# A change to a kernel

A Trainium2 kernel in raw Bass. Each change is traced through the code before it is run; then its result is given, and at the end why.

## The inputs

From the reference program:

~~~python
kernel_name = 'mk_gps_d1_gnn_r8_e2f42a'
~~~

The reference program's inputs, by name, type and shape:

~~~text
x: float32 [6250, 256]
src: int32 [200000]
dst: int32 [200000]
L0_gnn_W0: float32 [256, 256]
L0_gnn_b0: float32 [256]
L0_gnn_g0: float32 [256]
L0_gnn_beta0: float32 [256]
L0_gnn_W1: float32 [256, 256]
L0_gnn_b1: float32 [256]
L0_gnn_g1: float32 [256]
L0_gnn_beta1: float32 [256]
L0_mix_w_qkv: float32 [1536, 256]
L0_mix_w_out: float32 [256, 512]
L0_mix_b_out: float32 [256]
L0_ffn_Wr: float32 [256, 8]
L0_ffn_br: float32 [8]
L0_ffn_W1: float32 [8, 256, 512]
L0_ffn_b1: float32 [8, 512]
L0_ffn_W2: float32 [8, 512, 256]
L0_ffn_b2: float32 [8, 256]
L0_ffn_gamma: float32 [256]
L0_ffn_beta: float32 [256]
~~~

## The kernel

This version passes the check below. Parts that the changes do not touch are left out, as marked.

~~~python
from contextlib import ExitStack
import concourse.bass as bass
from concourse import mybir
F32 = mybir.dt.float32
F16 = mybir.dt.float16
I32 = mybir.dt.int32
I16 = mybir.dt.int16
U16 = mybir.dt.uint16
ALU = mybir.AluOpType
ACT = mybir.ActivationFunctionType
AX = mybir.AxisListType
P = 128
N = 6250
E = 200000
D = 256
DC = D // P
NT = 50
LAST = N // P
BLK = LAST + 1
NB = BLK + 1
EC = 1568
PAD_NODE = BLK * P
NCH = 1616
TW = 1632
GB = 8
SB = 16
SEGS = (64, 160, 576, 768)
SC = max(SEGS)
HB = NB // 2
NP = NT // 2
AW = D + 1
RW = 2 * D + 2
HEADS, DH = 8, 64
PAIRS = HEADS // 2
INNER = HEADS * DH
NE, F = 8, 512
FJ = 2 * F // P
EPS = 1e-5
X_SCALE = 2048.0
CAP = float(-(-N * 5 // (4 * NE)))
assert (E + (NB - 1) * (P - 1)) // P <= NCH and NCH % (2 * GB) == 0 and EC % (2 * SB) == 0
assert E <= P * EC and (E + (NB - 1) * (P - 1)) // P + -(-(P * EC - E) // P) <= TW
assert sum(SEGS) == EC and all(c % (2 * SB) == 0 for c in SEGS)
class Chain:
    def __init__(self, eng, sem):
        self.eng, self.sem, self.n, self.at = eng, sem, 0, 0
    def link(self, ins):
        ins.then_inc(self.sem, 1)
        self.n += 1
        self.eng.wait_ge(self.sem, self.at + self.n)
        if not isinstance(self.at, int):
            self.eng.nop(nofuse=True)
    def loop(self, count, links, body):
        first = self.n
        with self.eng.Fori(0, count) as i:
            self.at = i * links
            body(i)
            assert self.n - first == links, self.n - first
        self.at, self.n = 0, first + count * links
def pairs(eng, body):
    for p in range(2):
        body(p, p)
    with eng.Fori(1, (NP - 3) // 2) as i:
        for b in range(2):
            body(i * 2 + b, b)
    for p in range(NP - 3, NP):
        body(p, p % 2)
def gps_layer(nc, x, src, dst, w0, b0, g0, be0, w1, b1, g1, be1, wq, wkv, wo, bo,
              wr, br, fw1, fb1, fw2, fb2, ga, be, out):
    ctx = ExitStack()
    with ctx:
        def sb(name, shape, dt=F32):
            return ctx.enter_context(nc.sbuf_tensor(name, shape, dt))
        def sem(name):
            return ctx.enter_context(nc.semaphore(name))
        sorted_edges = nc.dram_tensor("sorted_edges", [P * TW, 1], I32, kind="Internal").ap()
        table = [nc.dram_tensor(f"table{n}", [NT * P, 2 * D], F16, kind="Internal").ap() for n in range(2)]
        xs = sb("xs", [P, NT * D])
        xn = sb("xn", [P, NT * D])
# ... lines 80 to 92 left out
        small = sb("small", [P, 320])
# ... lines 94 to 102 left out
        unscale_c = sb("unscale_c", [P, 2])
        fsc = sb("ffn_scales", [P, 8])
        aggi = agg[:, :].bitcast(I32)
        aggh = agg[:, :].bitcast(F16)
        e_src, e_dst = aggi[:, 0:EC], aggi[:, EC:2 * EC]
        e_pos, e_addr = agg[:, 2 * EC:3 * EC], aggi[:, 2 * EC:3 * EC]
        e_val = e_src
        e_blk = aggh[:, 6 * EC:7 * EC]
        e_mask = aggh[:, 7 * EC:8 * EC]
        e_scan = agg[:, 4 * EC:4 * EC + SC]
        m0 = 4 * EC + SC
        wkv_s = agg[:, m0:m0 + 2048]
        wq_s = agg[:, m0 + 2048:m0 + 3072]
        wo_s = agg[:, m0 + 3072:m0 + 4096]
        kv = agg[:, m0 + 4096:m0 + 5120]
        assert m0 + 5120 <= NT * AW
        ringf = ring[:, :, :, :].rearrange("p a b c -> p (a b c)").bitcast(F32)
        kv_sq = ringf[:, 0:1024]
        m_s = ringf[:, 1024:2048]
        dots_s = ringf[:, 2048:2560]
        zeros = ringf[:, 2560:3072]
        e_zero = ringf[:, 3072:3072 + SC // 2].bitcast(F16)
        e_sign = kv.bitcast(F16)[:, 0:EC]
        tri = ringf[:, 3456:3584]
        g_s = big[:, 0:512]
        gw = [big[:, 512:1024], big[:, 1024:1536]]
        gvec = [(big[:, 1536:1792], big[:, 1792:2048]), (big[:, 2048:2304], big[:, 2304:2560])]
        fw1_in, fw2_in = ringf[:, 0:2048], ringf[:, 2048:4096]
        w1p = big[:, 0:2048].bitcast(F16).rearrange("p (h c) -> p h c", h=2)
        w2p = big[:, 2048:4096].bitcast(F16).rearrange("p (h c) -> p h c", h=2)
        xfp = aggh.rearrange("p (t c) -> p t c", c=2 * AW)
        hid = [edst[:, n * 512:(n + 1) * 512].bitcast(F32) for n in range(2)]
        hp = ringf[:, 0:2048].bitcast(F16).rearrange("p (s h c) -> p s h c", s=4, h=2)
        fw_all = agg[:, 4 * EC + SC:4 * EC + SC + 4096]
        brow = [big[:, 2560:2816], big[:, 2816:3072]]
        b2two = xT[:, :, :].rearrange("p a b -> p (a b)")
        borow, b2row = big[0:1, 3072:3328], b2two[:, 0:D]
        stage = [big[:, 3328:3840], big[:, 0:512]]
        xTp = [xT[:, :, :].rearrange("p a b -> p (a b)"), ringf[:, 0:2 * D]]
        sel_f = sel[:, :, :, :].rearrange("p a b c -> p (a b c)").bitcast(F32)
        gab, beb = sel_f[:, 0:D], sel_f[:, D:2 * D]
        cnt = small[:, 0:NB]
        iota_b = small[:, 50:100]
        base = small[:, 100:150]
        nhalf = small[:, 150:200]
# ... lines 148 to 155 left out
        mean_s = ringf[:, 0:D]
        bank = [ctx.enter_context(nc.psum_tensor(f"bank{n}", [P, 512], F32)) for n in range(8)]
        def split(b):
            return sel[:, b, :, :].rearrange("p k c -> p (k c)").rearrange("p (t h d) -> p t h d", t=2, h=2)
        def two(ap):
            return ap.rearrange("p (t d) -> p t d", t=2)
        def both(ap):
            return ap.unsqueeze(1).to_broadcast([P, 2, D])
        def tile(buf, t, n=1):
            return buf[:, bass.ds(t * D, n * D)]
        s_edges, s_w, s_wmix, s_tabinit = sem("edges_in"), sem("weights_in"), sem("mix_weights_in"), sem("table_init")
        s_x = [sem(f"x_in{n}") for n in range(5)]
        s_const = sem("constants")
        s_pre = sem("pool_steps")
        s_cnt, s_tot, s_tot2, s_blkc, s_blkp = (sem("counts_ready"), sem("totals_ready"), sem("ends_column"),
                                                sem("chunk_compare"), sem("chunk_blocks"))
        s_endc, s_blkm = sem("block_ends"), sem("chunk_blocks_product")
        s_ci, s_sc = sem("chunk_iota"), sem("table_scales")
        s_rank = sem("segment_ranked")
        s_cin, s_sgn = sem("count_inputs"), sem("sign_sums")
        s_sidx = sem("scatter_indices")
        s_scat = [sem("scatter_even"), sem("scatter_odd")]
        s_back, s_tab = sem("sorted_back"), [[sem(f"table{l}_{p}_written") for p in ("even", "odd")] for l in range(2)]
        s_dve = sem("dve_chain")
        s_act = sem("act_chain")
        block = ctx.enter_context(nc.Block())
        s_sq1, s_rs1, s_nrm = sem("ln1_var"), sem("ln1_std"), sem("ln1_done")
        s_hi = [sem("table0_high"), sem("table1_high")]
        s_lo = [sem("table0_low"), sem("table1_low")]
        s_wc = sem("kv_weights_centred")
        s_mst, s_mtp, s_mxT, s_kvp, s_kvc, s_kvq, s_kvr, s_kvs, s_kn, s_dots = (
            sem("mix_staged"), sem("mix_transposed"), sem("mix_xT"), sem("kv_product"), sem("kv_copied"), sem("kv_squares"),
            sem("kv_var"), sem("kv_std"), sem("k_scaled"), sem("dots_added"))
        s_dd, s_mp, s_mc, s_gp, s_gc = (sem("dots_diag"), sem("m_product"), sem("m_copied"),
                                        sem("g_product"), sem("g_copied"))
        s_ost = sem("mixout_staged")
        s_otp, s_oxT, s_op, s_oa = sem("mixout_transposed"), sem("mixout_xT"), sem("mixout_product"), sem("mixout_added")
# ... lines 193 to 225 left out
        FN_GROUPS = LAST // 4
        assert LAST % 4 == 0
        @block.sync
        def _(sp):
            sp.dma_start(e_src, src).then_inc(s_edges, 16)
            sp.dma_start(e_dst, dst).then_inc(s_edges, 16)
            for n in range(5):
                w = NT // 5 * P
# ... lines 234 to 238 left out
            for l, (w, g, b, r) in enumerate(((w0, g0, be0, b0), (w1, g1, be1, b1))):
                sp.dma_start(gw[l].rearrange("p (c e) -> p c e", c=DC), w.rearrange("(c p) e -> p c e", p=P)).then_inc(s_w, 16)
                sp.dma_start(gvec[l][0], g.to_broadcast([P, D])).then_inc(s_w, 16)
                sp.dma_start(gvec[l][1], b.to_broadcast([P, D])).then_inc(s_w, 16)
                sp.dma_start(brow[l], r.to_broadcast([P, D])).then_inc(s_w, 16)
            sp.dma_start(borow, bo).then_inc(s_w, 16)
            sp.dma_start(wr_s[:, :].rearrange("p (c e) -> p c e", c=DC), wr.rearrange("(c p) e -> p c e", p=P)).then_inc(s_w, 16)
            sp.dma_start(br_s[:, :], br).then_inc(s_w, 16)
            def write_pair(l, p, b):
                sp.wait_ge(s_lo[l], p + 1)
                sp.dma_start(table[l][bass.ds(p * 2 * P, 2 * P), :].rearrange("(t p) c -> p t c", p=P),
                             sel[:, b, :, :].rearrange("p k c -> p (k c)").rearrange("p (t c) -> p t c", t=2)).then_inc(s_tab[l][b], 16)
            def write_table(l):
                with sp.Fori(0, NP // 2) as i:
                    for b in range(2):
                        write_pair(l, i * 2 + b, b)
                write_pair(l, NP - 1, 0)
            write_table(0)
            for n in range(4):
                if n == 0:
                    sp.wait_ge(s_oa, NP)
                else:
                    sp.wait_ge(s_wred, n)
# ... lines 262 to 271 left out
            for b in range(2):
                sp.wait_ge(s_scat[b], EC // 2 * 16)
            sp.dma_start(edst[:, :], sorted_edges.rearrange("(p c) o -> p (c o)", p=P)).then_inc(s_back, 16)
            write_table(1)
            sp.wait_ge(s_added[1], NCH + 4)
            sp.dma_start(gab, ga.to_broadcast([P, D])).then_inc(s_fvec, 16)
            sp.dma_start(beb, be.to_broadcast([P, D])).then_inc(s_fvec, 16)
            sp.wait_ge(s_pick, 1)
            _, chosen = nc.values_load_multi_w_load_instructions(small[0:1, 64:66].bitcast(I32), engines=(mybir.EngineType.SP,),
                                                                 min_val=0, max_val=NE - 1)
            for k, v in enumerate(chosen):
                sp.dma_start(fw1_in[:, k * 1024:(k + 1) * 1024].rearrange("p (c f) -> p c f", c=DC),
                             fw1[bass.ds(v, 1), :, :].rearrange("o (c p) f -> p (o c) f", p=P)).then_inc(s_fw1, 16)
                sp.dma_start(small[:, 80 + 4 * k:84 + 4 * k], fb1[bass.ds(v, 1), :, :].rearrange("o p c -> p (o c)")).then_inc(s_fw1, 16)
            for k, v in enumerate(chosen):
                sp.dma_start(fw2_in[:, k * 1024:(k + 1) * 1024].rearrange("p (c f) -> p c f", c=F // P),
                             fw2[bass.ds(v, 1), :, :].rearrange("o (c p) f -> p (o c) f", p=P)).then_inc(s_fw2, 16)
                sp.dma_start(b2two[:, k * D:(k + 1) * D], fb2[bass.ds(v, 1), :].to_broadcast([P, D])).then_inc(s_fw2, 16)
            with sp.Fori(0, FN_GROUPS) as g:
                sp.wait_ge(s_out, g + 1)
                sp.dma_start(out[bass.ds(g * 4 * P, 4 * P), :].rearrange("(t p) d -> p t d", p=P),
                             tile(xn, g * 4, 4).rearrange("p (t d) -> p t d", d=D)).then_inc(s_fdma, 16)
            sp.wait_ge(s_out, FN_GROUPS + 1)
            sp.dma_start(out[LAST * P:LAST * P + P, :], xn[:, LAST * D:LAST * D + D]).then_inc(s_fdma, 16)
            sp.wait_ge(s_fdma, 16 * (FN_GROUPS + 1))
        @block.gpsimd
        def _(pool):
            ch = Chain(pool, s_pre)
            pool.memset(small[:, :], 0.0).then_inc(s_const, 1)
            pool.wait_ge(s_const, 1)
            pool.iota(iota_b, [[1, NB]], base=0, channel_multiplier=0, allow_small_or_imprecise_dtypes=True).then_inc(s_const, 1)
            pool.memset(ones[:, :], 1.0).then_inc(s_const, 1)
            pool.iota(iota_p[:, :], [[1, P]], base=0, channel_multiplier=0, allow_small_or_imprecise_dtypes=True).then_inc(s_const, 1)
            ch.link(pool.memset(tri, 1.0))
            ch.link(pool.memset(ident[:, :], 0.0))
            ch.link(pool.memset(valid[:, :], 1.0))
            pool.affine_select(out=tri, in_=tri, compare_op=ALU.is_gt, fill=0.0, base=0,
                               pattern=[[1, P]], channel_multiplier=-1).then_inc(s_const, 1)
            pool.affine_select(out=ident[:, :], in_=ident[:, :], compare_op=ALU.not_equal, fill=1.0, base=0,
                               pattern=[[-1, P]], channel_multiplier=1).then_inc(s_const, 1)
            pool.affine_select(out=valid[:, :], in_=valid[:, :], compare_op=ALU.is_ge, fill=0.0, base=N - LAST * P - 1,
                               pattern=[[0, 1]], channel_multiplier=-1).then_inc(s_const, 1)
            pool.memset(eps_c[:, :], EPS).then_inc(s_const, 1)
            ch.link(pool.iota(edst[:, :], [[0, TW // 48], [1, 48]], base=0, channel_multiplier=48))
            ch.link(pool.tensor_scalar(edst[:, :], edst[:, :], 256.0, 128.0, op0=ALU.mult, op1=ALU.add))
            pool.dma_start(sorted_edges.rearrange("(p c) o -> p (c o)", p=P), edst[:, :]).then_inc(s_tabinit, 16)
            pool.iota(e_cmp, [[1, TW]], base=0, channel_multiplier=0, allow_small_or_imprecise_dtypes=True).then_inc(s_ci, 1)
            pool.wait_ge(s_tabinit, 16)
            def scatters(i, v):
                for b in range(2):
                    col = (i * 2 + b) * SB
                    if v:
                        pool.wait_ge(s_scat[b], i * (SB * 16))
                        pool.nop(nofuse=True)
                    pool.tensor_copy(idx_ring[:, b, :], e_addr[:, bass.ds(col, SB)]).then_inc(s_sidx, 1)
                    pool.tensor_copy(val_ring[:, b, :], e_val[:, bass.ds(col, SB)]).then_inc(s_sidx, 1)
                    pool.wait_ge(s_sidx, i * 4 + 2 * b + 2)
                    pool.nop(nofuse=True)
# ... lines 330 to 333 left out
            for n, cols in enumerate(SEGS):
                pool.wait_ge(s_rank, n + 1)
                if n == 0:
                    scatters(0, False)
# ... lines 338 to 342 left out
            for l in range(2):
                for b in range(2):
                    pool.wait_ge(s_tab[l][b], (NP + 1 - b) // 2 * 16)
                with pool.Fori(0, NCH // (2 * GB)) as i:
                    for b in range(2):
                        pool.wait_ge(s_gidx[l], i * 2 + b + 1)
                        pool.nop(nofuse=True)
                        for k in range(GB):
                            pool.indirect_dma_start(ring[:, b, k, 0:2 * D], None, table[l],
                                                    bass.IndirectOffsetOnAxis(ap=idx_ring[:, b, k:k + 1], axis=0)).then_inc(s_gath[l][b], 16)
                if l == 0:
                    pool.wait_ge(s_z[0], NP)
                    pool.memset(agg[:, :], 0.0).then_inc(s_zero, 1)
                with pool.Fori(0, NP) as p:
# ... lines 357 to 360 left out
            def xf_stage(p, b):
                pool.wait_ge(s_xf, p + 1)
                if not isinstance(p, int) or p >= 2:
                    pool.wait_ge(s_ft, p - 1)
                pool.nop(nofuse=True)
                pool.tensor_copy(stage[b], tile(xn, p * 2, 2)).then_inc(s_xc, 1)
            pairs(pool, xf_stage)
            pool.wait_ge(s_fvec, 32)
            with pool.Fori(0, NP) as p:
                pool.tensor_tensor(two(tile(xs, p * 2, 2)), two(tile(xs, p * 2, 2)), both(beb), op=ALU.add).then_inc(s_resb, 1)
            pool.wait_ge(s_xc, NP)
            pool.wait_ge(s_b2, 1)
            with pool.Fori(0, NP) as p:
                pool.tensor_tensor(two(tile(xn, p * 2, 2)), two(tile(xn, p * 2, 2)), both(b2row), op=ALU.add).then_inc(s_xfb, 1)
        @block.scalar
        def _(act):
            ch = Chain(act, s_act)
            act.wait_ge(s_const, 8)
            act.wait_ge(s_cin, 1)
            with act.Fori(0, (NB - HB) // 5) as i:
                for k in range(5):
                    b = i * 5 + k + HB
                    act.activation(e_sign, e_blk, ACT.Sign, bias=nhalf[:, bass.ds(b, 1)],
                                   accum_out=small[:, bass.ds(b + 200, 1)]).then_inc(s_act, 1)
                    act.wait_ge(s_act, i * 5 + k + 1)
                    act.nop(nofuse=True)
            act.sem_inc(s_sgn, 1)
            act.wait_ge(s_sq1, 1)
            act.activation(rstd[:, :], var_all, ACT.Sqrt, bias=eps_c[:, :]).then_inc(s_rs1, 1)
            def table_high(l, p, b):
                if not isinstance(p, int) or p >= 2:
                    act.wait_ge(s_tab[l][b], (p - b) * 8)
                    act.nop(nofuse=True)
                act.activation(split(b)[:, :, 0, :], two(tile(xn, p * 2, 2)), ACT.Copy,
                               scale=scale_c[:, l:l + 1]).then_inc(s_hi[l], 1)
            def first_high(p, b):
                act.wait_ge(s_nrm, p + 1)
                act.nop(nofuse=True)
                table_high(0, p, b)
            act.wait_ge(s_sc, 1)
            pairs(act, first_high)
            with act.Fori(0, NT) as t:
                act.activation(stage[0][:, 0:D], tile(xn, t), ACT.Copy).then_inc(s_mst, 1)
                act.wait_ge(s_mtp, t + 1)
                act.nop(nofuse=True)
# ... lines 406 to 408 left out
                act.activation(kv[:, 0:512], bank[0][:, :], ACT.Copy)
                act.activation(kv[:, 512:1024], bank[1][:, :], ACT.Copy).then_inc(s_kvc, 1)
                act.wait_ge(s_kvc, t + 1)
                act.nop(nofuse=True)
                act.activation(kv_sq, kv, ACT.Square).then_inc(s_kvq, 1)
                act.wait_ge(s_kvr, t + 1)
                act.nop(nofuse=True)
# ... lines 416 to 422 left out
            def mixout(p, b):
                act.activation(stage[0], tile(xn, p * 2, 2), ACT.Copy).then_inc(s_ost, 1)
                act.wait_ge(s_otp, p + 1)
                act.nop(nofuse=True)
                act.activation(xTp[b], bank[4 + b][:, :], ACT.Copy).then_inc(s_oxT, 1)
            pairs(act, mixout)
            for l in range(2):
                with act.Fori(0, NCH // (2 * GB)) as i:
                    for b in range(2):
                        act.wait_ge(s_chunk[l], (i * 2 + b + 1) * GB)
                        act.nop(nofuse=True)
                        act.activation(idx_ring[:, b, 0:GB], edst[:, bass.ds((i * 2 + b) * GB, GB)], ACT.Copy).then_inc(s_gidx[l], 1)
                def zT(p, b):
                    act.wait_ge(s_zt[l], p + 1)
                    if not isinstance(p, int) or p >= 2:
                        act.wait_ge(s_h[l], p - 1)
                    act.nop(nofuse=True)
                    act.activation(xTp[b], bank[4 + b][:, :], ACT.Copy).then_inc(s_zc[l], 1)
                pairs(act, zT)
                act.wait_ge(s_var[l], 1)
                act.activation(rstd[:, :], var_all, ACT.Sqrt, bias=eps_c[:, :]).then_inc(s_std[l], 1)
                def silu(p, b):
                    act.wait_ge(s_gb[l], p + 1)
                    act.nop(nofuse=True)
                    act.activation(tile(xn, p * 2, 2), tile(xn, p * 2, 2), ACT.Silu).then_inc(s_y[l], 1)
                    if l == 0:
                        act.wait_ge(s_y[0], p + 1)
                        act.nop(nofuse=True)
                        table_high(1, p, b)
                act.wait_ge(s_sc, 2)
                pairs(act, silu)
            act.wait_ge(s_var[2], 1)
            act.activation(rstd[:, :], var_all, ACT.Sqrt, bias=eps_c[:, :]).then_inc(s_std[2], 1)
            def xfT(p, b):
                act.wait_ge(s_ft, p + 1)
                act.nop(nofuse=True)
                act.activation(xfp[:, bass.ds(p * 2, 2), 0:D], two(bank[4 + b][:, :]), ACT.Copy, scale=X_SCALE).then_inc(s_fc, 1)
            pairs(act, xfT)
            for n in range(3):
# ... lines 462 to 471 left out
            def gelus(g, nt, before):
                w = nt * P
                for j in range(FJ):
# ... lines 475 to 479 left out
                    act.activation(hid[j % 2][:, 0:w], bank[4 + j % 4][:, 0:w], ACT.Gelu,
                                   bias=small[:, 80 + j:81 + j], scale=fsc[:, 3:4]).then_inc(s_gelu, 1)
                    act.wait_ge(s_gelu, n + 1)
                    if j == 3 and (not isinstance(g, int) or g > 0):
# ... lines 484 to 490 left out
            def std(g):
                act.wait_ge(s_fvar, g + 1)
                act.nop(nofuse=True)
                act.activation(small[:, 24:28], small[:, 20:24], ACT.Sqrt, bias=eps_c[:, :]).then_inc(s_fstd, 1)
            gelus(0, 4, False)
            with act.Fori(1, FN_GROUPS) as g:
# ... lines 497 to 500 left out
        def _(pe):
# ... lines 502 to 505 left out
            mm(bank[1][:, 0:NB], ones[:, :], cnt, start=True, stop=True)
            mm(bank[2][0:NB, 0:1], cnt, ones[:, 0:1], start=True, stop=True).then_inc(s_tot, 1)
            pe.wait_ge(s_tot2, 1)
            mm(bank[3][0:BLK, 0:1], tri[0:BLK, 0:BLK], small[0:BLK, 301:302], start=True, stop=False)
# ... lines 510 to 549 left out
            def transposes(stage_b, out_bank):
                for q in range(2 * DC):
                    m = pe.transpose(out_bank[:, q * P:(q + 1) * P], stage_b[:, q * P:(q + 1) * P], ident[:, :])
                return m
            def mixout(p, b):
                pe.wait_ge(s_ost, p + 1)
                transposes(stage[0], bank[4 + b]).then_inc(s_otp, 1)
                pe.wait_ge(s_oxT, p + 1)
                if not isinstance(p, int) or p >= 2:
                    pe.wait_ge(s_oa, p - 1)
                for q in range(2):
                    for c in range(DC):
                        mm(bank[b][:, q * D:(q + 1) * D], xTp[b][:, (q * DC + c) * P:(q * DC + c + 1) * P],
                           g_s[:, c * D:(c + 1) * D], start=c == 0, stop=False)
                    m = mm(bank[b][:, q * D:(q + 1) * D], ones[0:1, :], borow, start=False, stop=True)
                m.then_inc(s_op, 1)
            pairs(pe, mixout)
            pe.wait_ge(s_wred, 5)
            pe.wait_ge(s_oa, NP)
            for n in range(3):
                m = mm(bank[6][0:1, n * P:(n + 1) * P], small[:, 44 + n:45 + n], ident[:, :], start=True, stop=True)
# ... lines 571 to 573 left out
            for l in range(2):
# ... lines 575 to 577 left out
                if l == 0:
                    pe.wait_ge(s_oa, NP)
                with pe.Fori(0, NCH // (2 * GB)) as i:
                    for b in range(2):
# ... lines 582 to 589 left out
                def z_transposes(p, b):
                    pe.wait_ge(s_z[l], p + 1)
                    transposes(stage[b], bank[4 + b]).then_inc(s_zt[l], 1)
                def product(p, b):
                    if not isinstance(p, int) or p + 1 < NP:
                        z_transposes(p + 1, 1 - b)
                    pe.wait_ge(s_zc[l], p + 1)
                    if not isinstance(p, int) or p >= 2:
                        pe.wait_ge(s_hc[l], p - 1)
                    for q in range(2):
                        for c in range(DC):
                            m = mm(bank[6 + b][:, q * D:(q + 1) * D], xTp[b][:, (q * DC + c) * P:(q * DC + c + 1) * P],
                                   gw[l][:, c * D:(c + 1) * D], start=c == 0, stop=c == DC - 1)
                    m.then_inc(s_h[l], 1)
# ... lines 604 to 623 left out
            PARTS = ((0, 0), (0, 1), (1, 0))
            pe.wait_ge(s_w1l, 2)
            pe.wait_ge(s_fl, NP)
            def ups(g, j, nt):
                k, jj = j // 4, j % 4
                n = g * FJ + j
                if not isinstance(g, int) or n >= 4:
                    pe.wait_ge(s_gelu, n - 3)
                for c in range(DC):
                    w = k * 1024 + c * 512 + jj * P
                    for a, b in PARTS:
                        m = mm(bank[4 + j % 4][:, 0:nt * P], w1p[:, a, w:w + P],
                               xfp[:, bass.ds(g * 4, nt), b * D + c * P:b * D + (c + 1) * P],
                               start=c == a == b == 0, stop=c == DC - 1 and a == 1)
                m.then_inc(s_up, 1)
# ... lines 639 to 652 left out
            def experts(g, nt, after):
                for j in range(FJ):
                    if j + 2 < FJ:
                        ups(g, j + 2, nt)
                    elif after:
                        ups(g + 1, j + 2 - FJ, after)
                    downs(g, j, nt)
            ups(0, 0, 4)
            ups(0, 1, 4)
            experts(0, 4, 4)
            with pe.Fori(1, FN_GROUPS - 1) as g:
                experts(g, 4, 4)
            experts(FN_GROUPS - 1, 4, 1)
            experts(FN_GROUPS, 1, 0)
        @block.vector
        def _(dve):
            ch = Chain(dve, s_dve)
            link = ch.link
            dve.wait_ge(s_const, 8)
            dve.wait_ge(s_edges, 32)
            link(dve.tensor_scalar(e_addr, e_src, 7, None, op0=ALU.arith_shift_right))
            link(dve.tensor_copy(e_blk, e_addr))
            link(dve.tensor_scalar(e_src, e_src, P - 1, None, op0=ALU.bitwise_and))
            link(dve.scalar_tensor_tensor(e_val, e_dst, 256.0, e_src, op0=ALU.mult, op1=ALU.add))
            link(dve.memset(e_zero, 0.0))
            link(dve.tensor_scalar(nhalf, iota_b, -1.0, 0.5, op0=ALU.mult, op1=ALU.add))
            dve.sem_inc(s_cin, 1)
            def count(i):
                for k in range(5):
                    b = i * 5 + k
                    link(dve.tensor_scalar(e_mask, e_blk, iota_b[:, bass.ds(b, 1)], 0.0, op0=ALU.is_equal, op1=ALU.add,
                                           accum_out=cnt[:, bass.ds(b, 1)]))
            ch.loop(HB // 5, 5, count)
            link(dve.memset(small[:, NB + 200:NB + 201], -float(EC)))
            dve.wait_ge(s_sgn, 1)
            link(dve.tensor_tensor(cnt[:, HB:NB], small[:, HB + 200:NB + 200], small[:, HB + 201:NB + 201], op=ALU.subtract))
            dve.tensor_scalar(cnt[:, HB:NB], cnt[:, HB:NB], 0.5, None, op0=ALU.mult).then_inc(s_cnt, 1)
            dve.wait_ge(s_tot, 1)
            link(dve.tensor_scalar(tmpi, bank[1][:, 0:NB], float(P - 1), None, op0=ALU.add))
            link(dve.tensor_scalar(tmpi, tmpi, 7, None, op0=ALU.arith_shift_right))
            link(dve.tensor_copy(tmp, tmpi))
            link(dve.tensor_tensor_scan(cend, tmp, e_zero[:, 0:NB], 0.0, op0=ALU.add, op1=ALU.add))
            link(dve.tensor_sub(tmp, cend, tmp))
            link(dve.scalar_tensor_tensor(base, tmp, float(P), bank[0][:, 0:NB], op0=ALU.mult, op1=ALU.add))
            link(dve.tensor_scalar(base, base, -1.0, None, op0=ALU.add))
            link(dve.tensor_scalar(tmpi[0:NB, 0:1], bank[2][0:NB, 0:1], float(P - 1), None, op0=ALU.add))
            link(dve.tensor_scalar(tmpi[0:NB, 0:1], tmpi[0:NB, 0:1], 7, None, op0=ALU.arith_shift_right))
            dve.tensor_copy(small[0:NB, 301:302], tmpi[0:NB, 0:1]).then_inc(s_tot2, 1)
            for n, width in enumerate(SEGS):
                cols = slice(sum(SEGS[:n]), sum(SEGS[:n + 1]))
                scan = e_scan[:, 0:width]
                mask = e_mask[:, 0:width]
                def rank(i):
                    for k in range(5):
                        b = i * 5 + k
                        link(dve.tensor_scalar(mask, e_blk[:, cols], iota_b[:, bass.ds(b, 1)], None, op0=ALU.is_equal))
                        link(dve.tensor_tensor_scan(scan, mask, e_zero[:, 0:width], base[:, bass.ds(b, 1)], op0=ALU.add, op1=ALU.add))
                        dve.tensor_copy(base[:, bass.ds(b, 1)], scan[:, width - 1:width])
                        link(dve.copy_predicated(e_pos[:, cols], mask.bitcast(U16), scan))
                ch.loop(NB // 5, 15, rank)
                ip = e_addr[:, cols]
                link(dve.tensor_copy(ip, e_pos[:, cols]))
                link(dve.tensor_scalar(scan.bitcast(I32), ip, 7, None, op0=ALU.arith_shift_right))
                link(dve.tensor_scalar(ip, ip, P - 1, None, op0=ALU.bitwise_and))
                dve.scalar_tensor_tensor(ip, ip, float(TW), scan.bitcast(I32), op0=ALU.mult, op1=ALU.add).then_inc(s_rank, 1)
                dve.wait_ge(s_rank, n + 1)
            dve.wait_ge(s_endc, 1)
            link(dve.tensor_copy(small[0:BLK, 302:303], bank[3][0:BLK, 0:1]))
            dve.wait_ge(s_ci, 1)
            dve.tensor_scalar(e_cmp, e_cmp, small[0:BLK, 302:303], None, op0=ALU.is_ge).then_inc(s_blkc, 1)
            dve.wait_ge(s_blkm, 1)
            for n in range(4):
                w = TW // 4
                ins = dve.tensor_copy(blk_row[0:1, n * w:(n + 1) * w], bank[n][0:1, 0:w])
            ins.then_inc(s_blkp, 1)
            def stat_tile(buf, t):
                return dve.bn_stats(stats[:, bass.ds(t * 6, 6)], tile(buf, t))
            def variances(ready):
                sv = stats[:, :].rearrange("p (t c) -> p t c", c=6)
                link(dve.tensor_tensor(mean_all, sv[:, :, 1], sv[:, :, 4], op=ALU.add))
                link(dve.tensor_scalar(mean_all, mean_all, 0.5, None, op0=ALU.mult))
                link(dve.tensor_tensor(nmr[:, :], sv[:, :, 1], sv[:, :, 4], op=ALU.subtract))
                link(dve.tensor_tensor(nmr[:, :], nmr[:, :], nmr[:, :], op=ALU.mult))
                link(dve.tensor_tensor(var_all, sv[:, :, 2], sv[:, :, 5], op=ALU.add))
                link(dve.tensor_scalar(nmr[:, :], nmr[:, :], 0.25, None, op0=ALU.mult))
                dve.scalar_tensor_tensor(var_all, var_all, 1.0 / D, nmr[:, :], op0=ALU.mult, op1=ALU.add).then_inc(ready, 1)
            def finish_stats(std, value, signal=True):
                dve.wait_ge(std, value)
                link(dve.reciprocal(rstd[:, :], rstd[:, :]))
                ins = dve.scalar_tensor_tensor(nmr[:, :], mean_all, -1.0, rstd[:, :], op0=ALU.mult, op1=ALU.mult)
                if signal:
                    ins.then_inc(s_nmr, 1)
                else:
                    link(ins)
# ... lines 747 to 754 left out
            def table_low(l, p, b):
                dve.wait_ge(s_hi[l], p + 1)
                dve.nop(nofuse=True)
                dve.scalar_tensor_tensor(split(b)[:, :, 1, :], two(tile(xn, p * 2, 2)), scale_c[:, l:l + 1],
                                         split(b)[:, :, 0, :], op0=ALU.mult, op1=ALU.subtract).then_inc(s_lo[l], 1)
            def norm_pair(p):
                for q in range(2):
                    t = p * 2 + q
                    ins = dve.tensor_scalar(tile(xn, t), tile(xs, t), rstd[:, bass.ds(t, 1)], nmr[:, bass.ds(t, 1)],
                                            op0=ALU.mult, op1=ALU.add)
                return ins
            def first(p, b):
                if isinstance(p, int) and p == 0:
                    norm_pair(0).then_inc(s_nrm, 1)
                if not isinstance(p, int) or p + 1 < NP:
                    norm_pair(p + 1).then_inc(s_nrm, 1)
                table_low(0, p, b)
# ... lines 772 to 775 left out
            link(dve.tensor_scalar(small[:, 0:32], small[:, 0:32], -1.0 / DH, None, op0=ALU.mult))
            dve.tensor_tensor(wg, wg, small[:, 0:32].unsqueeze(2).to_broadcast([P, 32, DH]), op=ALU.add).then_inc(s_wc, 1)
            dve.memset(zeros, 0.0).then_inc(s_wc, 1)
            link(dve.memset(dots_s, 0.0))
            def kv_tile(t):
                dve.wait_ge(s_kvq, t + 1)
                dve.nop(nofuse=True)
                link(dve.tensor_reduce(small[:, 0:16], kv_sq.rearrange("p (g e) -> p g e", e=DH), axis=AX.X, op=ALU.add))
                link(dve.tensor_scalar(small[:, 0:16], small[:, 0:16], 1.0 / DH, EPS, op0=ALU.mult, op1=ALU.add))
                dve.tensor_tensor(small[:, 16:24], small[:, 0:8], small[:, 8:16], op=ALU.mult).then_inc(s_kvr, 1)
                dve.wait_ge(s_kvs, t + 1)
                dve.nop(nofuse=True)
                link(dve.reciprocal(small[:, 32:40], small[:, 24:32]))
                kg = kv[:, 0:512].rearrange("p (g e) -> p g e", e=DH)
                dve.tensor_tensor(kg, kg, small[:, 32:40].unsqueeze(2).to_broadcast([P, 8, DH]), op=ALU.mult).then_inc(s_kn, 1)
            ch.loop(NT, 3, kv_tile)
            dve.wait_ge(s_dots, NT + 1)
            for h in range(2):
# ... lines 794 to 796 left out
                if h == 0:
                    link(ins)
            ins.then_inc(s_dd, 1)
            with dve.Fori(0, NP // 2) as i:
                for b in range(2):
# ... lines 802 to 804 left out
                    dve.tensor_tensor(tile(xs, p * 2, 2), tile(xs, p * 2, 2), bank[b][:, :], op=ALU.add).then_inc(s_oa, 1)
            dve.wait_ge(s_op, NP)
            dve.tensor_tensor(tile(xs, NT - 2, 2), tile(xs, NT - 2, 2), bank[0][:, :], op=ALU.add).then_inc(s_oa, 1)
            dve.wait_ge(s_w, 16 * 11)
# ... lines 809 to 824 left out
            for n in range(4):
                dve.wait_ge(s_wmax, 16 * (n + 1))
                dve.tensor_reduce(small[:, 304 + n:305 + n], fw_all, axis=AX.X, op=ALU.max, apply_absolute_value=True).then_inc(s_wred, 1)
            dve.wait_ge(s_wmax, 16 * 5)
            link(dve.tensor_reduce(small[:, 46:47], fw_all[:, 0:NE * F // P], axis=AX.X, op=ALU.max, apply_absolute_value=True))
# ... lines 830 to 851 left out
            for l in range(2):
                def selectors(i, b):
                    dve.wait_ge(s_chunk[l], (i * 2 + b + 1) * GB)
                    dve.nop(nofuse=True)
                    dve.tensor_tensor(sel[:, b, :, :], iota_p[:, :].unsqueeze(1).to_broadcast([P, GB, P]),
                                      esrc[:, bass.ds((i * 2 + b) * GB, GB)].unsqueeze(2).to_broadcast([P, GB, P]),
                                      op=ALU.is_equal).then_inc(s_sel[l][b], 1)
                for b in range(2):
                    dve.wait_ge(s_tab[l][b], (NP + 1 - b) // 2 * 16)
                for b in range(2):
                    selectors(0, b)
# ... lines 863 to 876 left out
                            part = agg[:, bass.ds(where[k] * AW, AW)]
                            dve.tensor_tensor(part, part, bank[k % 4][:, 0:AW], op=ALU.add).then_inc(s_added[l], 1)
                        selectors(i + 1, b)
                dve.wait_ge(s_added[l], NCH + 4)
                u = small[:, 0:NT]
                link(dve.tensor_scalar(u, aggv[:, :, D], 1.0, None, op0=ALU.max))
                link(dve.reciprocal(u, u))
                link(dve.tensor_scalar(u, u, unscale_c[:, l:l + 1], None, op0=ALU.mult))
                def z_pair(p, b):
                    if not isinstance(p, int) or p >= 2:
                        dve.wait_ge(s_zt[l], p - 1)
                        dve.nop(nofuse=True)
                    for q in range(2):
                        t = p * 2 + q
                        ins = dve.scalar_tensor_tensor(stage[b][:, q * D:(q + 1) * D], agg[:, bass.ds(t * AW, D)],
                                                       small[:, bass.ds(t, 1)], tile(xn, t), op0=ALU.mult, op1=ALU.add)
                    ins.then_inc(s_z[l], 1)
                def h_pair(p, b):
                    dve.wait_ge(s_h[l], p + 1)
                    dve.nop(nofuse=True)
                    dve.tensor_tensor(two(tile(xn, p * 2, 2)), two(bank[6 + b][:, :]), both(brow[l]), op=ALU.add).then_inc(s_hc[l], 1)
                    if not isinstance(p, int) or p + 2 < NP:
                        z_pair(p + 2, b)
                    dve.wait_ge(s_hc[l], p + 1)
                    dve.nop(nofuse=True)
                    for q in range(2):
                        stat_tile(xn, p * 2 + q).then_inc(s_st[l], 1)
                z_pair(0, 0)
                z_pair(1, 1)
                pairs(dve, h_pair)
                dve.wait_ge(s_st[l], NT)
                variances(s_var[l])
                finish_stats(s_std[l], 1, False)
                if l == 0:
                    link(dve.memset(ring[:, :, :, 2 * D:2 * D + 1], 1.0))
                def scaled(p):
                    for q in range(2):
                        t = p * 2 + q
                        ins = dve.scalar_tensor_tensor(tile(xn, t), tile(xn, t), rstd[:, bass.ds(t, 1)], gvec[l][0],
                                                       op0=ALU.mult, op1=ALU.mult)
                    ins.then_inc(s_nr[l], 1)
                def emit(p, b):
                    if not isinstance(p, int) or p + 2 < NP:
# ... lines 920 to 922 left out
                    else:
                        dve.wait_ge(s_y[1], p + 1)
                        dve.nop(nofuse=True)
                        dve.tensor_tensor(tile(xs, p * 2, 2), tile(xs, p * 2, 2), tile(xn, p * 2, 2), op=ALU.add).then_inc(s_res, 1)
                        dve.wait_ge(s_res, p + 1)
                        dve.nop(nofuse=True)
# ... lines 929 to 936 left out
            def xfT_low(p, b):
                if not isinstance(p, int) or p + 2 < NP:
                    norm_pair(p + 2).then_inc(s_xf, 1)
                dve.wait_ge(s_fc, p + 1)
                dve.nop(nofuse=True)
                dve.scalar_tensor_tensor(xfp[:, bass.ds(p * 2, 2), D:2 * D], two(bank[4 + b][:, :]), X_SCALE,
                                         xfp[:, bass.ds(p * 2, 2), 0:D], op0=ALU.mult, op1=ALU.subtract).then_inc(s_fl, 1)
            norm_pair(0).then_inc(s_xf, 1)
            norm_pair(1).then_inc(s_xf, 1)
            pairs(dve, xfT_low)
            dve.wait_ge(s_mean, 1)
            for c in range(DC):
                ins = dve.tensor_scalar(mean_s[:, c * P:(c + 1) * P], ones[:, :], bank[c][:, 0:1], 1.0 / N, op0=ALU.mult, op1=ALU.mult)
            ins.then_inc(s_mb, 1)
            w8, e8, c8, o8, p8 = (small[:, 8 * n:8 * n + 8] for n in (0, 1, 2, 3, 4))
            one = small[:, 60:61]
            def softmax(src_ap, dst_ap, n):
                link(dve.tensor_reduce(one, src_ap, axis=AX.X, op=ALU.max))
                dve.tensor_scalar(w8, src_ap, one, None, op0=ALU.subtract).then_inc(s_exin, 1)
                dve.wait_ge(s_ex, n)
                dve.nop(nofuse=True)
                link(dve.tensor_reduce(one, e8, axis=AX.X, op=ALU.add))
                link(dve.reciprocal(one, one))
                link(dve.tensor_scalar(dst_ap, e8, one, None, op0=ALU.mult))
# ... lines 961 to 991 left out
            for k in range(2):
                cols = slice(k * 1024, (k + 1) * 1024)
                dve.tensor_scalar(fw2_in[:, cols], fw2_in[:, cols], tw[k], fsc[:, 1:2], op0=ALU.mult, op1=ALU.mult).then_inc(s_w2t, 1)
            for k in range(2):
                cols = slice(k * 1024, (k + 1) * 1024)
                dve.wait_ge(s_w2h, k + 1)
                dve.tensor_tensor(w2p[:, 1, cols], fw2_in[:, cols], w2p[:, 0, cols], op=ALU.subtract).then_inc(s_w2l, 1)
            link(dve.tensor_scalar(b2two[:, D:2 * D], b2two[:, D:2 * D], tw[1], None, op0=ALU.mult))
            dve.scalar_tensor_tensor(b2row, b2row, tw[0], b2two[:, D:2 * D], op0=ALU.mult, op1=ALU.add).then_inc(s_b2, 1)
            def add_outputs(g, nt):
                dve.wait_ge(s_xfb, g * 2 + min(nt, 2))
                for q in range(nt):
                    t = g * 4 + q
                    dve.wait_ge(s_outp, t + 1)
                    dve.nop(nofuse=True)
                    dve.scalar_tensor_tensor(tile(xn, t), bank[q][:, 0:D], fsc[:, 4:5], tile(xn, t),
                                             op0=ALU.mult, op1=ALU.add).then_inc(s_fo, 1)
            def out_stats(g, nt):
                dve.wait_ge(s_fo, g * 4 + nt)
                dve.nop(nofuse=True)
                for q in range(nt):
                    ins = dve.bn_stats(stats[:, q * 6:q * 6 + 6], tile(xn, g * 4 + q))
                link(ins)
                for q in range(nt):
                    ins = dve.bn_aggr(mv[:, q * 2:q * 2 + 2], stats[:, q * 6:q * 6 + 6])
                link(ins)
                dve.tensor_copy(small[:, 20:20 + nt], mv[:, 0:2 * nt].rearrange("p (q c) -> p q c", c=2)[:, :, 1]).then_inc(s_fvar, 1)
            def out_norm(g, nt):
# ... lines 1020 to 1027 left out
                for q in range(nt):
                    t = g * 4 + q
                    ins = dve.scalar_tensor_tensor(tile(xn, t), tile(xn, t), small[:, 28 + q:29 + q], tile(xs, t),
                                                   op0=ALU.mult, op1=ALU.add)
                ins.then_inc(s_out, 1)
            def lows(g, nt, before):
                w = nt * P
                for j in range(FJ):
# ... lines 1036 to 1043 left out
                    if before and j == 5:
                        out_norm(g - 1, 4)
            dve.wait_ge(s_resb, NP)
            lows(0, 4, False)
            ch.loop(FN_GROUPS - 1, 3, lambda i: lows(i + 1, 4, True))
# ... lines 1049 to 1052 left out
def kernel(**inputs):
# ... lines 1054 to 1065 left out
    def row(name):
        return a[name].reshape(1, -1)
# ... lines 1068 to 1078 left out
    args = {n: nc.dram_tensor(f"in_{n}", v.shape, mybir.dt.from_np(v.dtype), kind="ExternalInput").ap() for n, v in arrays.items()}
    out = nc.dram_tensor("out", (NT * P, D), F32, kind="ExternalOutput").ap()
# ... lines 1081 to 1084 left out
~~~

## The check

Each version is built for the chip and then run in the instruction-level simulator with its race detector on. The run must end, and the outputs must be finite and agree with the reference within bounds. A version can fail by a data race, a semaphore race, a deadlock, NaN or inf, wrong values, a read of memory that it has not written, or a refusal by the build. The simulator fills memory that was never written with NaN and refuses most reads of bytes that still belong to an earlier tile.

## Change 1, to the kernel above

~~~diff
--- before.py
+++ after.py
@@ -24,9 +24,10 @@
 TW = 1632
 GB = 8
 SB = 16
-SEGS = (64, 160, 576, 768)
+ES, EW = 3, 64
+SEGS = (EW,) * ES + (608, 768)
 SC = max(SEGS)
-HB = NB // 2
+HB = 35
 NP = NT // 2
 AW = D + 1
 RW = 2 * D + 2
@@ -118,6 +119,11 @@
         assert m0 + 5120 <= NT * AW
         ringf = ring[:, :, :, :].rearrange("p a b c -> p (a b c)").bitcast(F32)
         kv_sq = ringf[:, 0:1024]
+        r_mask = xn[:, 0:NB * (EW + 1)].rearrange("p (b w) -> p b w", b=NB)
+        r_scan = xn[:, NB * (EW + 1):2 * NB * (EW + 1)].rearrange("p (b w) -> p b w", b=NB)
+        r_pos = xn[:, 2 * NB * (EW + 1):2 * NB * (EW + 1) + NB * EW].rearrange("p (b w) -> p b w", b=NB)
+        r0 = 2 * NB * (EW + 1) + NB * EW
+        r_keep = xn[:, r0:r0 + NB * (EW + 1) // 2].bitcast(F16)
         m_s = ringf[:, 1024:2048]
         dots_s = ringf[:, 2048:2560]
         zeros = ringf[:, 2560:3072]
@@ -171,7 +177,7 @@
                                                 sem("chunk_compare"), sem("chunk_blocks"))
         s_endc, s_blkm = sem("block_ends"), sem("chunk_blocks_product")
         s_ci, s_sc = sem("chunk_iota"), sem("table_scales")
-        s_rank = sem("segment_ranked")
+        s_rank, s_keep = sem("segment_ranked"), sem("block_starts")
         s_cin, s_sgn = sem("count_inputs"), sem("sign_sums")
         s_sidx = sem("scatter_indices")
         s_scat = [sem("scatter_even"), sem("scatter_odd")]
@@ -305,6 +311,8 @@
             ch.link(pool.memset(tri, 1.0))
             ch.link(pool.memset(ident[:, :], 0.0))
             ch.link(pool.memset(valid[:, :], 1.0))
+            ch.link(pool.memset(r_keep, 1.0))
+            pool.memset(r_keep.rearrange("p (b w) -> p b w", b=NB)[:, :, 0], 0.0).then_inc(s_keep, 1)
             pool.affine_select(out=tri, in_=tri, compare_op=ALU.is_gt, fill=0.0, base=0,
                                pattern=[[1, P]], channel_multiplier=-1).then_inc(s_const, 1)
             pool.affine_select(out=ident[:, :], in_=ident[:, :], compare_op=ALU.not_equal, fill=1.0, base=0,
@@ -381,10 +389,7 @@
                 for k in range(5):
                     b = i * 5 + k + HB
                     act.activation(e_sign, e_blk, ACT.Sign, bias=nhalf[:, bass.ds(b, 1)],
-                                   accum_out=small[:, bass.ds(b + 200, 1)]).then_inc(s_act, 1)
-                    act.wait_ge(s_act, i * 5 + k + 1)
-                    act.nop(nofuse=True)
-            act.sem_inc(s_sgn, 1)
+                                   accum_out=small[:, bass.ds(b + 200, 1)]).then_inc(s_sgn, 1)
             act.wait_ge(s_sq1, 1)
             act.activation(rstd[:, :], var_all, ACT.Sqrt, bias=eps_c[:, :]).then_inc(s_rs1, 1)
             def table_high(l, p, b):
@@ -672,21 +677,22 @@
             dve.wait_ge(s_edges, 32)
             link(dve.tensor_scalar(e_addr, e_src, 7, None, op0=ALU.arith_shift_right))
             link(dve.tensor_copy(e_blk, e_addr))
-            link(dve.tensor_scalar(e_src, e_src, P - 1, None, op0=ALU.bitwise_and))
-            link(dve.scalar_tensor_tensor(e_val, e_dst, 256.0, e_src, op0=ALU.mult, op1=ALU.add))
-            link(dve.memset(e_zero, 0.0))
             link(dve.tensor_scalar(nhalf, iota_b, -1.0, 0.5, op0=ALU.mult, op1=ALU.add))
             dve.sem_inc(s_cin, 1)
             def count(i):
                 for k in range(5):
                     b = i * 5 + k
-                    link(dve.tensor_scalar(e_mask, e_blk, iota_b[:, bass.ds(b, 1)], 0.0, op0=ALU.is_equal, op1=ALU.add,
-                                           accum_out=cnt[:, bass.ds(b, 1)]))
-            ch.loop(HB // 5, 5, count)
+                    ins = dve.tensor_scalar(e_mask, e_blk, iota_b[:, bass.ds(b, 1)], 0.0, op0=ALU.is_equal, op1=ALU.add,
+                                            accum_out=cnt[:, bass.ds(b, 1)])
+                link(ins)
+            ch.loop(HB // 5, 1, count)
             link(dve.memset(small[:, NB + 200:NB + 201], -float(EC)))
-            dve.wait_ge(s_sgn, 1)
+            dve.wait_ge(s_sgn, NB - HB)
             link(dve.tensor_tensor(cnt[:, HB:NB], small[:, HB + 200:NB + 200], small[:, HB + 201:NB + 201], op=ALU.subtract))
             dve.tensor_scalar(cnt[:, HB:NB], cnt[:, HB:NB], 0.5, None, op0=ALU.mult).then_inc(s_cnt, 1)
+            link(dve.tensor_scalar(e_src, e_src, P - 1, None, op0=ALU.bitwise_and))
+            link(dve.scalar_tensor_tensor(e_val, e_dst, 256.0, e_src, op0=ALU.mult, op1=ALU.add))
+            link(dve.memset(e_zero, 0.0))
             dve.wait_ge(s_tot, 1)
             link(dve.tensor_scalar(tmpi, bank[1][:, 0:NB], float(P - 1), None, op0=ALU.add))
             link(dve.tensor_scalar(tmpi, tmpi, 7, None, op0=ALU.arith_shift_right))
@@ -694,11 +700,28 @@
             link(dve.tensor_tensor_scan(cend, tmp, e_zero[:, 0:NB], 0.0, op0=ALU.add, op1=ALU.add))
             link(dve.tensor_sub(tmp, cend, tmp))
             link(dve.scalar_tensor_tensor(base, tmp, float(P), bank[0][:, 0:NB], op0=ALU.mult, op1=ALU.add))
-            link(dve.tensor_scalar(base, base, -1.0, None, op0=ALU.add))
+            link(dve.tensor_scalar(r_mask[:, :, 0], base, -1.0, None, op0=ALU.add))
             link(dve.tensor_scalar(tmpi[0:NB, 0:1], bank[2][0:NB, 0:1], float(P - 1), None, op0=ALU.add))
             link(dve.tensor_scalar(tmpi[0:NB, 0:1], tmpi[0:NB, 0:1], 7, None, op0=ALU.arith_shift_right))
             dve.tensor_copy(small[0:NB, 301:302], tmpi[0:NB, 0:1]).then_inc(s_tot2, 1)
-            for n, width in enumerate(SEGS):
+            def addresses(ip, scan):
+                link(dve.tensor_scalar(scan.bitcast(I32), ip, 7, None, op0=ALU.arith_shift_right))
+                link(dve.tensor_scalar(ip, ip, P - 1, None, op0=ALU.bitwise_and))
+                return dve.scalar_tensor_tensor(ip, ip, float(TW), scan.bitcast(I32), op0=ALU.mult, op1=ALU.add)
+            dve.wait_ge(s_keep, 1)
+            def rank_all(n):
+                link(dve.tensor_tensor(r_mask[:, :, 1:], e_blk[:, bass.ds(n * EW, EW)].unsqueeze(1).to_broadcast([P, NB, EW]),
+                                       iota_b.unsqueeze(2).to_broadcast([P, NB, EW]), op=ALU.is_equal))
+                link(dve.tensor_tensor_scan(r_scan.rearrange("p b w -> p (b w)"), r_keep, r_mask.rearrange("p b w -> p (b w)"),
+                                            0.0, op0=ALU.mult, op1=ALU.add))
+                dve.tensor_copy(r_mask[:, :, 0], r_scan[:, :, EW])
+                link(dve.tensor_tensor(r_pos, r_scan[:, :, 1:], r_mask[:, :, 1:], op=ALU.mult))
+                ip = e_addr[:, bass.ds(n * EW, EW)]
+                link(dve.tensor_reduce(ip, r_pos.rearrange("p b w -> p w b"), axis=AX.X, op=ALU.add))
+                addresses(ip, e_scan[:, 0:EW]).then_inc(s_rank, 1)
+            ch.loop(ES, 6, rank_all)
+            link(dve.tensor_copy(base, r_mask[:, :, 0]))
+            for n, width in list(enumerate(SEGS))[ES:]:
                 cols = slice(sum(SEGS[:n]), sum(SEGS[:n + 1]))
                 scan = e_scan[:, 0:width]
                 mask = e_mask[:, 0:width]
@@ -710,11 +733,8 @@
                         dve.tensor_copy(base[:, bass.ds(b, 1)], scan[:, width - 1:width])
                         link(dve.copy_predicated(e_pos[:, cols], mask.bitcast(U16), scan))
                 ch.loop(NB // 5, 15, rank)
-                ip = e_addr[:, cols]
-                link(dve.tensor_copy(ip, e_pos[:, cols]))
-                link(dve.tensor_scalar(scan.bitcast(I32), ip, 7, None, op0=ALU.arith_shift_right))
-                link(dve.tensor_scalar(ip, ip, P - 1, None, op0=ALU.bitwise_and))
-                dve.scalar_tensor_tensor(ip, ip, float(TW), scan.bitcast(I32), op0=ALU.mult, op1=ALU.add).then_inc(s_rank, 1)
+                link(dve.tensor_copy(e_addr[:, cols], e_pos[:, cols]))
+                addresses(e_addr[:, cols], scan).then_inc(s_rank, 1)
                 dve.wait_ge(s_rank, n + 1)
             dve.wait_ge(s_endc, 1)
             link(dve.tensor_copy(small[0:BLK, 302:303], bank[3][0:BLK, 0:1]))
@@ -892,11 +912,11 @@
                                                        small[:, bass.ds(t, 1)], tile(xn, t), op0=ALU.mult, op1=ALU.add)
                     ins.then_inc(s_z[l], 1)
                 def h_pair(p, b):
+                    if not isinstance(p, int) or p + 2 < NP:
+                        z_pair(p + 2, b)
                     dve.wait_ge(s_h[l], p + 1)
                     dve.nop(nofuse=True)
                     dve.tensor_tensor(two(tile(xn, p * 2, 2)), two(bank[6 + b][:, :]), both(brow[l]), op=ALU.add).then_inc(s_hc[l], 1)
-                    if not isinstance(p, int) or p + 2 < NP:
-                        z_pair(p + 2, b)
                     dve.wait_ge(s_hc[l], p + 1)
                     dve.nop(nofuse=True)
                     for q in range(2):
~~~

### Trace

1. The diff, in order.
 - `SEGS` becomes (64, 64, 64, 608, 768), and `HB` goes from 25 to 35.
 - `r_mask`, `r_scan`, `r_pos` and `r_keep` are views of `xn`. `s_keep` is new.
 - Pool adds two memsets of `r_keep`.
 - ACT drops the `s_act` waits and puts `s_sgn` on each activation.
 - DVE moves the `e_src`, `e_val` and `e_zero` writes behind the counts. It links once per five counts and waits `s_sgn` at 15.
 - `base - 1` goes to `r_mask[:, :, 0]`. `addresses` and `rank_all` are added, and the old rank loop starts at segment 3.
 - `h_pair` runs `z_pair(p + 2, b)` before its wait on `s_h`.

2. Constants. 3·64 + 608 + 768 = 1568 = EC. 64, 608 and 768 are multiples of 32. SC stays 768, so `m0` does not move. NB = 50, so DVE counts blocks 0..34 in 7 trips and ACT takes blocks 35..49 in 3 trips, 15 increments. `wait_ge(s_sgn, NB - HB)` is 15 and is met only by the last one. The scatter loop is partly left out, but each new width is a whole number of 32-column trips.

3. Sign counts. ACT writes `small` 235..249, and DVE puts -1568 in column 250. The subtraction reads 235:250 and 236:251, both fifteen wide. S_b - S_(b+1) is twice the count of block b, and halving gives it. All columns are filled before the read.

4. Do the removed waits expose a read? `e_sign` and `e_mask` are discarded results that no instruction reads back. Each accumulator output goes to its own column. The Trainium skill says ScalarE and VectorE queues are strict FIFO, and warns that a same-engine read-after-write still needs a semaphore. No such read exists inside either loop: `nhalf` and `e_blk` are linked earlier, and `iota_b` is behind the wait on `s_const`. Columns 0..34 of `cnt` reach PE through later links and `s_cnt`. What remains is overwriting of the discard buffers by one FIFO engine. In the count loop, the link on the fifth instruction covers the four before it on that queue. The printed ACT code never calls `ch.link`, so no visible count depends on the 25 increments that `s_act` lost.

5. Moved preparation. `e_addr` takes `e_src >> 7` and `e_blk` copies it before `s_cin`. `e_src` is masked later, and ACT reads only `e_blk`. `e_val` is linked before the first `s_rank`, which precedes Pool's copies. `e_zero` is linked before the `cend` scan; it occupies `ringf` 3072:3456 and `tri` starts at 3456, so they are disjoint.

6. The `xn` layout. `r_mask` is 0:3250, `r_scan` 3250:6500, `r_pos` 6500:9700, and `r_keep` 9700:11325, which holds 3250 fp16 values. `xn` has 12800 columns. Printed users of `xn` begin with `norm_pair`, which reads `xs` and writes `xn` on DVE after ranking; ACT waits `s_nrm`. The storage of `e_cmp`, `tmp` and the x loads is in left-out lines, so an alias there cannot be judged.

7. `r_keep`. Pool links the memset to 1.0, then zeroes element 0 of every 65 and signals `s_keep`. DVE waits for it before any scan of `rank_all`. The eight `s_const` increments are unchanged.

8. `rank_all(0)`. Column 0 of each block holds base - 1, linked. The compare fills columns 1..64 from `e_blk[:, 0:64]`. The flat scan computes keep·state + mask: at column 0 it is 0·state + base - 1, then one is added per match. Operand sizes are all 3250 and no unwritten element is read. Column 64 is the carry. The product keeps the position only in the matching block, and the sum over 50 blocks is that position. Each source block lies in 0..49, padding included, so one term is nonzero. Positions are below 2^24, so fp32 is exact.

9. Is the unlinked carry copy safe? `dve.tensor_copy(r_mask[:, :, 0], r_scan[:, :, EW])` reads a linked scan. The next instruction reads only columns 1..64 of `r_mask`, disjoint elements. The carry is read in the next trip's scan, behind four further links of this trip and one of the next. After trip 2, `link(dve.tensor_copy(base, ...))` also follows those links. There is no stale carry.

10. Link count: compare, scan, product, reduce and two in `addresses` make 6, as `ch.loop(ES, 6, ...)` asserts. Trip 0 waits at first+1..6, trip 1 at first+7..12, trip 2 at first+13..18. The final address op raises `s_rank` to 1, 2, 3 on completion. The next trip uses other `e_addr` columns and overwrites `e_scan` only after four new links. Segment 3 waits for 4, segment 4 for 5, matching Pool's five waits.

11. Operands. The 3-D broadcasts resemble those in `selectors`. The strided reduce is over the free axis, which VectorE supports; no operand of `rank_all` is in PSUM. The output `ip` is int32 with `op=ALU.add`. Would a builder check on accumulation refuse it? The Trainium skill says VectorE computes in fp32, and its int32 rejection concerns reading the accumulator instruction, not this reduce. Four-byte integer output is not a narrow float, but no printed line settles the builder's test. This stays as a doubt.

12. Reordered `h_pair`. At p = 0, `z_pair(2, 0)` waits `s_zt` ≥ 1, which is the transpose that read `stage[0]`. PE issues it before product 0. At p = 10, `z_pair(12, 0)` waits `s_zt` ≥ 11. PE's product(9) issues z_transposes(10) after `s_z` ≥ 11, already supplied by h_pair(8). That product needs `s_hc` ≥ 8 only after issuing the transpose. At p = 23 and 24 no z_pair runs. No cycle forms. The z read touches pair p + 2 of `xn` and the bias write touches pair p, so they are disjoint. `s_hc` still guards the statistics read.

13. Weighing. No certain fault follows. The riskiest new access is the cross-trip read of `r_mask[:, :, 0]`, closed by the link on the `r_pos` product behind the copy. Residual risks are the builder's view of an int32 add-reduction, an unseen alias of `xn`, and the race detector's view of the unlinked discard writes. The forecast is that the version passes.

Verdict before the run: it passes the check (chance of passing: 70 in 100).

### Result

The version was refused by the build.

~~~text
ValueError: Not accumulating in float32! This might be a precision bug. Fix or silence `with nc.allow_low_precision(reason=...):`
  line 672, in gps_layer: @block.vector
  line 722, in _: ch.loop(ES, 6, rank_all)
  line 58, in loop: body(i)
  line 720, in rank_all: link(dve.tensor_reduce(ip, r_pos.rearrange("p b w -> p w b"), axis=AX.X, op=ALU.add))
~~~

## Trying a fix

Step 11 raised this as a doubt. Message line 720 is the `dve.tensor_reduce` with `op=ALU.add` whose output `ip` is a view of int32 `e_addr`; 722 is its `ch.loop(ES, 6, rank_all)`. The sum needs a float32 output, then a cast. The view `e_pos` supplies one.

~~~diff
--- before.py
+++ after.py
@@ -718,7 +718,9 @@
                 link(dve.tensor_tensor(r_pos, r_scan[:, :, 1:], r_mask[:, :, 1:], op=ALU.mult))
                 ip = e_addr[:, bass.ds(n * EW, EW)]
-                link(dve.tensor_reduce(ip, r_pos.rearrange("p b w -> p w b"), axis=AX.X, op=ALU.add))
+                pos = e_pos[:, bass.ds(n * EW, EW)]
+                link(dve.tensor_reduce(pos, r_pos.rearrange("p b w -> p w b"), axis=AX.X, op=ALU.add))
+                link(dve.tensor_copy(ip, pos))
                 addresses(ip, e_scan[:, 0:EW]).then_inc(s_rank, 1)
-            ch.loop(ES, 6, rank_all)
+            ch.loop(ES, 7, rank_all)
             link(dve.tensor_copy(base, r_mask[:, :, 0]))
             for n, width in list(enumerate(SEGS))[ES:]:
~~~

The reduce now writes float32 `e_pos`, and a linked copy casts it to `e_addr` over the same bytes, as the later segments already do. Compare, scan, product, reduce, copy and two address links make 7, so the loop's assertion holds. No space is added. The build refusal hid every run-time test, so an alias of `xn` in left-out lines or a race report remains possible; passing is still likelier. Chance of passing: 76 in 100.

The patched version failed with a data race.

~~~text
RaceCondition: Single-core race (core 0)
WRITE(agg) without proper synchronization with prior op WRITE(agg) which is DVE instruction #4, but this WRITE is only synchronized with DVE instructions through #3.
Prior Instruction I-3543 : DVE TensorScalarPtr out=[dt.float16@agg_set+10976:[[25700, 128], [1, 1568]], dt.float32@small_set:R[DVE_tmp_3541][[320, 128], [1, 1]]] in=[dt.float16@agg_set+9408:[[25700, 128], [1, 1568]], dt.float32@small_set:R[DVE_tmp_3548][[320, 128], [1, 1]], 0] op0=AluOpType.is_equal reverse0=False op1=AluOpType.add reverse1=False apply_transpose=False is_tensor_scalar_addr=False is_scalar_tensor_tensor=False is_tensor_tensor_scan=False negate_second_output=False 
[cut]
~~~

### A second try, on top of the first

The build refusal is gone, and a fault that it hid now shows. Three linked DVE instructions, for `e_addr`, `e_blk` and `nhalf`, precede `count`, so instruction #4 is its first compare. Its output at 10976 is 7·1568 in fp16, which is `e_mask`; its input at 9408 is `e_blk`. The message is cut before the second write, which the code shows to be the next compare into `e_mask`, synchronized only through #3. The change moved `link` behind the group of five, so four discard writes have no wait after them. Step 4 let this pass as FIFO order. The ACT loop has the same slip: it dropped the wait between writes of `e_sign`. Each write needs its completion awaited before the next. The ACT wait can use `s_sgn`, whose increments the change already placed there.

~~~diff
--- before.py
+++ after.py
@@ -391,4 +391,6 @@
                     act.activation(e_sign, e_blk, ACT.Sign, bias=nhalf[:, bass.ds(b, 1)],
                                    accum_out=small[:, bass.ds(b + 200, 1)]).then_inc(s_sgn, 1)
+                    act.wait_ge(s_sgn, i * 5 + k + 1)
+                    act.nop(nofuse=True)
             act.wait_ge(s_sq1, 1)
             act.activation(rstd[:, :], var_all, ACT.Sqrt, bias=eps_c[:, :]).then_inc(s_rs1, 1)
@@ -683,8 +685,7 @@
                 for k in range(5):
                     b = i * 5 + k
-                    ins = dve.tensor_scalar(e_mask, e_blk, iota_b[:, bass.ds(b, 1)], 0.0, op0=ALU.is_equal, op1=ALU.add,
-                                            accum_out=cnt[:, bass.ds(b, 1)])
-                link(ins)
-            ch.loop(HB // 5, 1, count)
+                    link(dve.tensor_scalar(e_mask, e_blk, iota_b[:, bass.ds(b, 1)], 0.0, op0=ALU.is_equal, op1=ALU.add,
+                                           accum_out=cnt[:, bass.ds(b, 1)]))
+            ch.loop(HB // 5, 5, count)
             link(dve.memset(small[:, NB + 200:NB + 201], -float(EC)))
             dve.wait_ge(s_sgn, NB - HB)
~~~

Every write of `e_mask` and `e_sign` now follows a wait on the one before. Seven trips of five links make 35, and the ACT waits run from 1 to 15, so the DVE wait at 15 stays exact. Both loops regain the form that passed. The ranking on `xn` has not been reached by the race report: its unlinked carry copy touches disjoint elements, but a hidden alias in left-out lines remains possible. Passing is likelier. Chance of passing: 77 in 100.

The patched version passed the check.

The run confirms that the refusal and the race are gone; the patched version was not run on a chip. The patch cures both faults for the check. It gives up one link per five counts and the ACT activations without a wait between them. "Each write needs its completion awaited before the next" holds only while the writes share one buffer; separate discard buffers would also do. No printed report names `e_sign`, so the same fault in the ACT loop is inferred, and no run tested the ACT waits alone.

## Why change 1 failed

The rule comes from the build's message: an add-reduction must have a float32 output unless it is built under `nc.allow_low_precision`, which the message offers as the other way out and which no run tried. The refusal follows the output's dtype, not the size of the sum; positions stay below 128 · 1632 = 208896, so the values themselves would fit. Before the change these lines held no reduction. The rank was picked by `copy_predicated` into float32 `e_pos` and only then converted.

The second rule comes from the race report: two VectorE writes to the same bytes need a completion wait or an explicit drain between them, even where no instruction reads the result. Queue order alone does not satisfy the detector there. The report does not extend this to every engine: the printed PE code accumulates several matmuls into one bank with no wait between them, and it passes. Before the change, a link after every count and an `s_act` wait after every activation supplied that order.

On a chip. The build refuses this version, so no program exists and nothing reaches a chip.

The trace in hindsight. Step 11 asked the right question and then wrote "Four-byte integer output is not a narrow float, but no printed line settles the builder's test". It leaned on the idea that only narrow floats are at risk. The other printed `tensor_reduce` adds write float32: `small[:, 0:16]` and `one`. The int32 output was the one that departed from them.

Step 13 kept the doubt as a residual risk and forecast a pass. The link counts in steps 9 and 10 recount correctly, six links included. Step 8 says that one term is nonzero, but the edge at position 0 has only zero terms; the sum is still right. Exact values do not answer a dtype test.

Step 4 was wrong for the check. It looked for a read of the discarded results, found none, and let FIFO issue stand for order between writes. The second run reported exactly such a pair on `e_mask`. Step 13 did name the unlinked discard writes as a risk, and called the carry read the riskiest access. The patched version passed with the carry copy still unlinked.

To carry over. When a change adds a `tensor_reduce` with `op=ALU.add`, trace its output name back to its view's dtype. An int32 output is refused by this builder even when every sum is exact, so look for a float32 output followed by a converting copy, or for an enclosing `nc.allow_low_precision`. When a change removes waits on VectorE, look for repeated writes to one buffer as well as for reads: a discarded result still has to be ordered for the race detector.
